# A change to a kernel

A Trainium2 kernel in raw Bass. Each change is traced through the code before it is run; then its result is given, and at the end why.

## The inputs

From the reference program:

~~~python
kernel_name = 'mk_gnn_resnorm_d1_gnn_r32_ce6c53'
~~~

The reference program's inputs, by name, type and shape:

~~~text
x: float32 [3125, 128]
src: int32 [53125]
dst: int32 [53125]
edge_attr_64: float32 [53125, 64]
L0_gnn_u: float32 [1, 4]
L0_gnn_W1: float32 [192, 128]
L0_gnn_b1: float32 [128]
L0_gnn_g1: float32 [128]
L0_gnn_be1: float32 [128]
L0_gnn_W2: float32 [256, 256]
L0_gnn_b2: float32 [256]
L0_gnn_g2: float32 [256]
L0_gnn_be2: float32 [256]
L0_gnn_Wl: float32 [256, 128]
L0_gnn_bl: float32 [128]
~~~

## The kernel

This version passes the check below. Parts that the changes do not touch are left out, as marked.

~~~python
from contextlib import ExitStack
import concourse.bass as bass
from concourse import mybir
F32 = mybir.dt.float32
BF16 = mybir.dt.bfloat16
I32 = mybir.dt.int32
ALU = mybir.AluOpType
ACT = mybir.ActivationFunctionType
AX_X = mybir.AxisListType.X
P = 128
EPS = 1e-5
TINY = 1e-20
TILES = 4
GROUP = TILES * P
U = 4
KEEP = 3
WIN = 64
BEYOND = 64
WIDE = 256
EARLY = 3
# ... lines 21 to 32 stand in the diff
    NAGG = NB * WIDE
    assert NAGG >= N + WIN and NI % 2 == 0
    CH = 4 * PN
    CHUNKS = [(c, min(CH, N - c)) for c in range(0, N, CH)]
# ... lines 37 to 45 left out
    spill = nc.dram_tensor("spill", (NI, P, TILES * F), F32, kind="Internal").ap()
    rc_dram = nc.dram_tensor("rc_dram", (N,), F32, kind="Internal").ap()
    hot_dram = nc.dram_tensor("hot_dram", (NI, P, U * TILES * WIN), BF16, kind="Internal").ap()
    ctx = ExitStack()
    with ctx:
        def sb(name, shape, dt=F32):
            return ctx.enter_context(nc.sbuf_tensor(name, shape, dt))
        def pb(name, shape):
            return ctx.enter_context(nc.psum_tensor(name, shape, F32))
        def sem(name):
            return ctx.enter_context(nc.semaphore(name))
# ... lines 57 to 71 stand in the diff
        srci = sb("srci", [P, TILES, NG], I32)
        loc = sb("loc", [P, TILES, NG])
        basei = sb("basei", [1, NG], I32)
        ident = sb("ident", [P, P])
# ... lines 76 to 78 left out
        ones = sb("ones", [P, 1])
        onesb = sb("onesb", [P, P], BF16)
        epsc = sb("epsc", [P, 1])
# ... lines 82 to 96 left out
        at = NI * KEEP * GF
# ... lines 98 to 135 left out
        assert H2 * N + NT * F + (H2 + H2 + 1) * P <= 9 * KEEP * GF and near <= (NI - 3) * KEEP * GF
        XP = 10
        XW = XP * NT
        XN = PN // XP
        XLAST = (PN - XN * XP) * NT
# ... lines 141 to 147 stand in the diff
        psS = pb("psS", [P, 512])
# ... lines 149 to 157 stand in the diff
        s_w1x = sem("w1x_loaded")
        s_w = sem("w_loaded")
# ... lines 160 to 172 left out
        s_zr = sem("zeros_ready")
        s_tab = sem("table_written")
# ... lines 175 to 192 stand in the diff
        s_onesf = sem("ones_ready")
        cnt_summed = sem("cnt_columns_summed")
# ... lines 195 to 197 left out
        s_sqrt1 = sem("bn1_sqrt")
        s_uin = sem("diag_u_ready")
# ... lines 200 to 206 stand in the diff
        s_cc = sem("counts_compact")
        s_rc = sem("reciprocals_ready")
# ... lines 209 to 246 left out
        C_SUM, C_G, C_BE, C_B1, C_M, C_Q, C_V, C_SD, C_R, C_S, C_T, C_U, C_AG = range(13)
        k2 = col[:, 14:20]
        rootc = col[:, 22:23]
        def c(i, n=1):
# ... lines 251 to 260 stand in the diff
            return isinstance(i, int) and U * i + q < back_by
        def normalise(act, b, zv, zov):
# ... lines 263 to 267 left out
        def counts_out(q):
            q.dma_start(cntc[0:PN, :], cnt[0:1, 0:N]).then_inc(s_cc, 16)
        def counts_to_dram(q):
            q.wait_ge(s_rc, 2)
            q.dma_start(rc_dram.rearrange("(p t) -> p t", t=NT), cntc[0:PN, :]).then_inc(s_rcd, 16)
        def counts_back(q, k):
# ... lines 274 to 277 left out
            q.dma_start(cnt[:, cut], rc_dram[cut].partition_broadcast(P)).then_inc(s_rcb, 16)
# ... lines 279 to 283 left out
        def general(dve, resg):
            iota0, now = giota[:, 0:WIDE], giota[:, WIDE:2 * WIDE]
            dve.tensor_copy(work[0:1, 2, 0:NG], basei[0:1, :]).then_inc(g_base, 1)
# ... lines 287 to 293 stand in the diff
            dve.tensor_tensor(loc[:, :, :], loc[:, :, :],
                              psT[0][:, 0:NG].unsqueeze(1).broadcast_to([P, TILES, NG]), ALU.add).then_inc(g_iota, 1)
            with dve.Fori(0, NI) as i:
                for q in range(U):
# ... lines 298 to 304 left out
                    with dve.Fori(0, NB) as b:
                        dve.wait_ge(g_iota, (NB + 1) * g + b + 2)
                        for j in range(TILES):
                            last = dve.tensor_scalar(ghot[:, j * WIDE:(j + 1) * WIDE], now,
                                                     loc[:, j, bass.ds(g, 1)], None, ALU.is_equal)
                        last.then_inc(g_hot, 1)
                        dve.wait_ge(g_hot, NB * g + b + 1)
                        dve.tensor_scalar(now, now, float(WIDE), None, ALU.add).then_inc(g_iota, 1)
# ... lines 313 to 316 left out
                        dve.tensor_tensor(n, n, psH[1][:, 0:WIDE], ALU.add).then_inc(g_added, 1)
                        dve.wait_ge(g_added, NB * g + b + 1)
            none = res[:, NI * KEEP * GF - NAGG:NI * KEEP * GF]
            dve.tensor_scalar(none, cnt[:, :], 0.0, None, ALU.is_equal).then_inc(g_added, 1)
            dve.wait_ge(g_added, NB * NG + 1)
            dve.sem_inc(s_masked, 1)
            dve.tensor_scalar(none, none, c(C_U), -1.0, ALU.mult, ALU.mult).then_inc(g_added, 1)
# ... lines 324 to 329 left out
        def _(sp):
# ... lines 331 to 337 left out
            sp.dma_start(w1e[0:FE, 0, :], W1[F:F + FE, :]).then_inc(s_cols, 16)
            sp.dma_start(w1e[FE:P, 1, :], W1[F:F + FE, :]).then_inc(s_cols, 16)
            sp.dma_start(w2x, W2[0:F, :]).then_inc(s_cols, 16)
            for k, v in ((C_G, g1), (C_BE, be1), (C_B1, b1)):
# ... lines 342 to 354 stand in the diff
            for part in YSAVES:
                t, n = part[0][0], sum(w for _, w in part)
# ... lines 357 to 360 left out
            for k, v in enumerate((g2, be2, b2)):
# ... lines 362 to 373 stand in the diff
                sp.dma_start((hotb, hotb2)[par][:, :, :].rearrange("p q w -> p (q w)"),
                             hot_dram[bass.ds(i, 1), :, :].rearrange("a p w -> (a p) w")
                             ).then_inc(hot_back[par], 16)
            def load_back(i):
                sp.wait_ge(m_ready, U * i + 1)
                sp.sem_inc(slot_passed, 1)
                sp.wait_ge(reload, 16 * (i + 1))
                sp.sem_inc(slot_passed, 1)
                sp.dma_start(resg(i, 0), spill[bass.ds(i + 1, 1), :, :].rearrange("a p f -> (a p) f")
                             ).then_inc(reload, 16)
# ... lines 384 to 395 left out
            def load_rest():
# ... lines 397 to 400 left out
                for a, b in CUTS:
                    sp.dma_start(xnv2[a:b, RCN * XTP:NT, :],
                                 x[RCN * XTP * PN:N, :].rearrange("(t p) f -> p t f", p=PN)[a:b]).then_inc(s_nodein, 16)
            def load_weights():
                sp.dma_start(w2, W2[F:2 * F, :]).then_inc(s_nodein, 16)
# ... lines 406 to 415 stand in the diff
                def load_step(i, par):
                    sp.wait_ge(hotf_ready, U * (i - 1))
                    sp.sem_inc(slot_passed, 1)
                    load_hot(i, par)
# ... lines 420 to 428 left out
                with sp.Fori(5, NI // 2) as k:
                    for par in range(2):
                        load_step(2 * k + par, par)
# ... lines 432 to 437 stand in the diff
                    sp.sem_inc(slot_passed, 1)
                    sp.dma_start(back, spill[bass.ds(i, 1), :, :].rearrange("a p f -> (a p) f")
# ... lines 440 to 462 left out
        def _(pool):
            pool.memset(ident[:, :], 0.0).then_inc(s_pool, 1)
# ... lines 465 to 472 left out
            pool.memset(ones[:, :], 1.0)
# ... lines 474 to 480 stand in the diff
                        bass.IndirectOffsetOnAxis(ap=srci[:, j, q:q + 1], axis=0)
                    ).then_inc(x_gathered[q], 16)
# ... lines 483 to 501 stand in the diff
                    pool.wait_ge(s_yps, len(BATCH))
# ... lines 503 to 508 left out
            def add_window(i, q):
                g = U * i + q
                base = nc.values_load(basei[0:1, bass.ds(g, 1)], engines=(mybir.EngineType.Pool,), min_val=0,
                                      max_val=N, skip_runtime_bounds_check_because="dst holds node numbers")
# ... lines 513 to 516 left out
                pool.tensor_tensor(w, w, wsum[:, q, :], ALU.add).then_inc(agg_added, 1)
# ... lines 518 to 536 left out
        def _(pe):
            pe.wait_ge(s_ident, 1)
            def spread_bases():
                pe.wait_ge(s_rowf, 2)
                pe.matmul(psT[0][:, 0:NG], drowb[0:NG, :], ident[0:NG, 0:NG], start=True, stop=True)
                pe.transpose(psT[1][0:1, 0:NG], rowst[0:NG, 2:3], ident[0:NG, 0:NG]).then_inc(s_rowt, 1)
            xtv = xt0.rearrange("f (t p) -> f t p", t=NT)
            LISTS = len(BATCH) - 1
            for b, (t0, n) in enumerate(BATCH):
# ... lines 546 to 552 left out
                for t in range(n):
                    last = pe.matmul(psH[b % 2][0:PN, t * F:(t + 1) * F], xtv[:, t0 + t, :], w1x[:, :],
                                     start=True, stop=True)
                last.then_inc(s_yps, 1)
# ... lines 557 to 588 stand in the diff
                    for j in range(TILES):
# ... lines 590 to 602 stand in the diff
                    pe.wait_ge(x_out, H2 * k)
                for h in range(H2):
# ... lines 605 to 641 stand in the diff
            wide = pe.value_load(rowi[0:1, 0:1], min_val=0, max_val=N)
            def window_sum(i, q):
# ... lines 644 to 648 left out
                for j in range(TILES):
                    n = min(WIN + BEYOND, (TILES - j) * WIN)
                    last = pe.matmul(psA[q][:, 0:n], mx[:, q, j * F:(j + 1) * F], hotf[:, q, j * WIN:j * WIN + n],
                                     start=(j == 0), stop=(j == TILES - 1))
                last.then_inc(summed, 1)
            pe.wait_ge(cnt_whole, len(COLS))
# ... lines 655 to 660 left out
            with pe.Else():
# ... lines 662 to 664 left out
                with pe.Fori(0, NG) as g:
                    with pe.Fori(0, NB) as b:
# ... lines 667 to 671 left out
                        for j in range(TILES):
                            last = pe.matmul(psH[1][:, 0:WIDE], onesf,
# ... lines 674 to 676 left out
            for h in range(H2):
                last = pe.matmul(psX[:, 2 * F + h:2 * F + h + 1], w2[:, h * P:(h + 1) * P], c(C_U), start=True,
# ... lines 679 to 691 left out
            def bias(b):
# ... lines 693 to 700 left out
            for b, (t0, n) in enumerate(BATCH):
                pe.wait_ge(s_h2r, b + 1 if b < DVE_RELU else H2 * (b + 1) - DVE_RELU)
                pe.wait_ge(s_h2rd, min(b + 1, DVE_RELU))
                for t in range(n):
                    o = BANK[b][0:PN, t * F:(t + 1) * F]
                    for h in range(H2):
                        n0 = h * N + (t0 + t) * PN
                        last = pe.matmul(o, h2r[:, n0:n0 + PN], wl[:, h * F:(h + 1) * F], start=False,
                                         stop=(t == n - 1 and h == H2 - 1))
                last.then_inc(s_ops, 1)
# ... lines 711 to 713 left out
        def _(act):
# ... lines 715 to 718 left out
            act.dma_start(dsti.bitcast(I32).rearrange("p (j g) -> p j g", j=TILES), dst).then_inc(s_rows, 16)
            for b, (t, n) in enumerate(BATCH):
                act.wait_ge(s_yps, b + 1)
                act.activation(ysb[0:PN, t * F:(t + n) * F], psH[b % 2][0:PN, 0:n * F], ACT.Copy).then_inc(s_ysb, 1)
            def x_rows_out(q):
                act.wait_ge(xg_turned, q + 1)
# ... lines 725 to 742 stand in the diff
                    act.wait_ge(x_saved, 16 * k)
                for h in range(H2):
                    act.activation(h2x[:, h * XW:h * XW + n * NT], psT[1][:, h * XW:h * XW + n * NT], ACT.Copy).then_inc(x_out, 1)
# ... lines 746 to 802 stand in the diff
                g = U * i + q
                if q == 0:
                    act.wait_ge(hot_back[par], 16 * uses)
                if not first(i, q, 4):
                    act.wait_ge(summed, g - 3)
                act.activation(hotf[:, q, :], (hotb, hotb2)[par][:, q, :], ACT.Copy).then_inc(hotf_ready, 1)
            def window_out(i, q):
# ... lines 810 to 813 left out
                act.activation(wsum[:, q, :], psA[q][:, 0:WIN], ACT.Copy).then_inc(wsum_ready, 1)
# ... lines 815 to 821 left out
            act.wait_ge(prod_ready, NG)
# ... lines 823 to 830 left out
            for n, (c0, cw) in enumerate(CHUNKS):
                act.wait_ge(s_h2, H2 * (n + 1))
# ... lines 833 to 845 left out
            def relu(n):
                c0, cw = CHUNKS[n]
                for h in range(H2 if n >= DVE_RELU else 1):
                    act.activation(h2r[:, h * N + c0:h * N + c0 + cw], h2[:, h * N + c0:h * N + c0 + cw], ACT.Relu,
                                   bias=colh[:, 12 + h:13 + h], scale=colh[:, 10 + h:11 + h]).then_inc(s_h2r, 1)
# ... lines 851 to 860 left out
        def _(dve):
            chain = [0]
            def link(ins):
                chain[0] += 1
                ins.then_inc(s_dv, 1)
# ... lines 866 to 871 left out
            dve.tensor_tensor(w1x[:, :], w1x[:, :], sgn, ALU.mult).then_inc(s_wsgn, 1)
# ... lines 873 to 878 left out
            dve.tensor_tensor(rowst[0:NG, 2:3], rowst[0:NG, 1:2], rowst[0:NG, 0:1], ALU.subtract).then_inc(s_rowf, 1)
            dve.wait_ge(s_cols, 16 * 6)
            for a in range(2):
                last = dve.tensor_tensor(w1e[:, a, :], w1e[:, a, :], sgn, ALU.mult)
            last.then_inc(s_wsgn, 1)
            link(dve.tensor_scalar(c(C_AG), c(C_G), 0.0, 2.0, ALU.is_ge, ALU.mult))
            link(dve.tensor_scalar(c(C_AG), c(C_AG), -1.0, None, ALU.add))
            link(dve.tensor_tensor(c(C_B1), c(C_B1), c(C_AG), ALU.mult))
            link(dve.tensor_tensor(c(C_AG), c(C_G), c(C_AG), ALU.mult))
            link(dve.tensor_scalar(c(C_AG), c(C_AG), TINY, None, ALU.max))
# ... lines 889 to 895 stand in the diff
            link(dve.tensor_reduce(rowc[0:1, 0:1], psT[1][0:1, 0:NG], AX_X, ALU.max))
            dve.tensor_copy(lows, psT[0][0:1, 0:NG])
            link(dve.tensor_copy(basei[0:1, :], psT[0][0:1, 0:NG]))
            link(dve.tensor_tensor(highs, psT[1][0:1, 0:NG], lows, ALU.add))
            dve.memset(col[:, C_M:C_M + 1], 0.0).then_inc(s_idx, 1)
            link(dve.tensor_tensor(highs[:, 0:NG - U], highs[:, 0:NG - U], lows[:, U:NG], ALU.subtract))
# ... lines 902 to 979 stand in the diff
            dve.wait_ge(s_ups, 1)
            def maxes(i, q):
                g = U * i + q
                if not first(i, q, 4):
# ... lines 984 to 986 left out
                else:
                    dve.wait_ge(reload, 16 * (i + 1))
                    hin = back if isinstance(i, int) and i == 0 else resg(i - 1, 0)
                dve.tensor_tensor(tiles(mx[:, q, :]), tiles(hin), negu, ALU.max).then_inc(m_ready, 1)
# ... lines 991 to 996 stand in the diff
                sum_step(0)
                dve.wait_ge(agg_set, 2)
                dve.tensor_scalar(agg[:, :], agg[:, :], c(C_U), -1.0, ALU.mult, ALU.mult).then_inc(agg_set, 1)
# ... lines 1000 to 1006 left out
            dve.tensor_scalar(w2, w2, c(C_S), None, ALU.mult).then_inc(s_w2s, 1)
# ... lines 1008 to 1013 left out
            for n, (c0, cw) in enumerate(CHUNKS):
                for h in range(H2):
# ... lines 1016 to 1018 left out
                    dve.tensor_tensor(hc, BANK[k % len(BANK)][:, 0:cw], hc, ALU.add).then_inc(s_h2, 1)
                dve.wait_ge(s_h2, H2 * n + 1)
# ... lines 1021 to 1042 left out
            for h in range(H2):
                last = dve.scalar_tensor_tensor(out=colh[:, 12 + h:13 + h], in0=colh[:, 14 + h:15 + h],
# ... lines 1045 to 1068 left out
            def row_stats(b):
                t0, n = BATCH[b]
                dve.wait_ge(s_z, b + 1)
                for t in range(t0, t0 + n):
                    ins = dve.bn_stats(b3[:, t, :], zv[:, t, :])
                ins.then_inc(s_rst, 1)
            def join_stats(b):
                t0, n = BATCH[b]
                dve.wait_ge(s_rst, b + 1)
                for t in range(t0, t0 + n):
                    ins = dve.bn_aggr(m3[:, t, :], b3[:, t, :])
# ... lines 1080 to 1106 left out
_INS = ['x', 'src', 'dst', 'edge_attr_64', 'L0_gnn_W1', 'L0_gnn_b1', 'L0_gnn_g1', 'L0_gnn_be1', 'L0_gnn_W2',
        'L0_gnn_b2', 'L0_gnn_g2', 'L0_gnn_be2', 'L0_gnn_Wl', 'L0_gnn_bl']
def kernel(**inputs):
# ... lines 1110 to 1115 left out
    x, src, dst, ea = (given[name] for name in _INS[:4])
    N, F = x.shape
    E, FE = ea.shape
    NT = 25
    NG = -(-E // GROUP)
    def whole_groups(a, fill):
        return np.concatenate([a, np.full((NG * GROUP - E,) + a.shape[1:], fill, a.dtype)])
    src, dst, ea = whole_groups(src, N), whole_groups(dst, N), whole_groups(ea, 0)
    laid = {
        'x': x,
        'x_turned': x.reshape(N // NT, NT, F).transpose(2, 1, 0),
# ... lines 1127 to 1133 stand in the diff
        a = np.ascontiguousarray(a)
        arrays[f"in_{name}"] = a
        args.append(nc.dram_tensor(f"in_{name}", a.shape, mybir.dt.from_np(a.dtype), kind="ExternalInput").ap())
    shape = inputs['x'].shape
# ... lines 1138 to 1141 left out
~~~

## The check

Each version is built for the chip and then run in the instruction-level simulator with its race detector on. The run must end, and the outputs must be finite and agree with the reference within bounds. A version can fail by a data race, a semaphore race, a deadlock, NaN or inf, wrong values, a read of memory that it has not written, or a refusal by the build. The simulator fills memory that was never written with NaN and refuses most reads of bytes that still belong to an earlier tile. The race detector takes semaphore waits and drains, with what follows from them, as order. Queue order serves between TensorE's matmuls and transposes, except in the row-tile case below; on another engine it does not order a compute instruction's write after an earlier compute instruction's read, whatever the distance. It also counts as data races, when nothing orders them, two engines on one PSUM bank and 32-partition quadrant, reads included; two matmuls from different row tiles of one tiling mode into one bank and quadrant; and two Pool instructions in which different Q7 cores both read or both write the same 16 partitions, the cores being counted from each operand's start partition. A wait on an engine's compute instruction covers its earlier compute instructions. Most reads of SBUF or PSUM bytes last written under another tensor's name are refused, padding included.

## Change 1, to the kernel above

~~~diff
--- before.py
+++ after.py
@@ -21,12 +21,12 @@
 QUAD = 32
 def gnn_kernel(nc, E, x, xt, src, dst, dst_rows, ea, W1, b1, g1, be1, W2, b2, g2, be2, Wl, bl, out):
     N, F = x.shape
-    NG, FE = ea.shape[0], ea.shape[1] // 2
+    NI, FE = ea.shape[0], ea.shape[1] // 2
     H2 = W2.shape[1] // P
     NT = 25
     PN = N // NT
-    NI = NG // U
-    assert F == P and FE * 2 == P and NT * PN == N and NG == NI * U and H2 == 2
+    NG = NI * U
+    assert F == P and FE * 2 == P and NT * PN == N and H2 == 2
     assert (NG - 1) * GROUP < E <= NG * GROUP
     YROWS = 25 * P
     NB = (N + WIDE) // WIDE
@@ -57,15 +57,18 @@
         GF = TILES * F
         res = sb("res", [P, NI * KEEP * GF])
         work = sb("work", [P, 6, GF])
-        away = work[:, 0, :]
-        sq = work[:, 4:6, :]
+        away = [work[:, 0, :], work[:, 1, :]]
+        folded = work[:, 3, 2 * F:3 * F]
+        gdiag = work[:, 3, 3 * F:4 * F]
         mx = work[:, 0:4, :]
         onesf = work[:, 3, F:2 * F]
         back = work[:, 4, :]
         work2 = sb("work2", [P, 4, TILES * WIN])
-        eat = work2
+        eat = [work2[:, :, :].rearrange("p q e -> p (q e)"), work[:, 4:6, :].rearrange("p a f -> p (a f)")]
         hotf = work2
         hotb = sb("hotb", [P, U, TILES * WIN], BF16)
+        hotb1 = work[:, 2, :].bitcast(BF16).rearrange("p (q w) -> p q w", q=U)
+        hot = [hotb, hotb1]
         hotb2 = work[:, 5, :].bitcast(BF16).rearrange("p (q w) -> p q w", q=U)
         agg = sb("agg", [P, NAGG])
         cnt = sb("cnt", [P, NAGG])
@@ -141,7 +144,7 @@
         w2x = agg[:, 0:H2 * P]
         h2x = agg[:, 3 * GF:3 * GF + H2 * XW]
         xgt = [agg[:, (1 + k) * GF:(2 + k) * GF] for k in range(2)]
-        assert H2 * XW <= 512 and XLAST and XN + 1 <= (NI * KEEP * GF - N) // (KEEP * GF) - 1
+        assert H2 * XW <= 512 and XLAST and XN % 2 == 0 and XN + 1 <= (NI * KEEP * GF - N) // (KEEP * GF) - 1
         psT = [pb(f"psT{i}", [P, 512]) for i in range(2)]
         psH = [pb(f"psH{i}", [P, GF]) for i in range(2)]
         psC = [pb(f"psC{i}", [P, GF]) for i in range(2)]
@@ -149,9 +152,10 @@
         psX = pb("psX", [P, 512])
         psA = [psH[0], psH[1], psC[0], psC[1]]
         psP = [psH[0], psH[1], psT[0], psC[1]]
+        gram = psX[:, 0:F]
         negu = psX[:, 0:F].unsqueeze(1).broadcast_to([P, TILES, F])
         COLS = [(k, min(512, NAGG - k)) for k in range(0, NAGG, 512)]
-        psK = [psT[1], psC[0], psH[0], psH[1]]
+        psK = [psT[1], psC[0], psH[0]]
         assert NG <= P and WIN * U <= 512
         BANK = [psT[0], psT[1], psS] + psA
         s_x = [sem(f"x_loaded{k}") for k in range(len(XLOADS))]
@@ -175,18 +179,17 @@
         x_ps = sem("w2_x_psum")
         x_out = sem("w2_x_copied")
         x_saved = sem("w2_x_saved")
-        ea_loaded = [sem(f"ea_loaded{i}") for i in range(U)]
+        ea_loaded = [sem(f"ea_loaded{i}") for i in range(2)]
         prod_ready = sem("ea_product_ready")
-        gathered = [sem(f"gathered{i}") for i in range(U)]
+        gathered = [[sem(f"gathered{p}_{i}") for i in range(U)] for p in range(2)]
         x_gathered = [sem(f"x_rows_gathered{i}") for i in range(EARLY)]
         xg_turned = sem("x_rows_turned")
         xg_copied = sem("x_rows_copied")
         h_ready = sem("h_ready")
-        sq_ready = sem("sq_ready")
         h_summed = sem("h_summed")
-        sq_summed = sem("sq_summed")
+        grammed = sem("gram_added")
         s_folded = sem("sums_folded")
-        spilled = sem("spilled")
+        spilled = [sem(f"spilled{p}") for p in range(2)]
         hotb_ready = sem("hotb_ready")
         cnt_ps = sem("cnt_psum_ready")
         cnt_placed = sem("cnt_rows_placed")
@@ -200,7 +203,7 @@
         s_ups = sem("u_spread")
         reload = sem("group_back")
         slot_passed = sem("slot_passed")
-        hot_saved = sem("hot_saved")
+        hot_saved = [sem(f"hot_saved{p}") for p in range(2)]
         hot_back = [sem(f"hot_back{i}") for i in range(2)]
         sums_over = sem("sums_over")
         s_masked = sem("edgeless_marked")
@@ -251,10 +254,8 @@
             return col[:, i:i + n]
         def resg(i, q):
             return res[:, bass.ds((i * KEEP + q) * GF, GF)]
-        def slot(i, q):
-            return resg(i, q) if q < KEEP else away
-        def sq_fold(k):
-            return sq[:, 0, k * F:(k + 1) * F]
+        def slot(i, par, q):
+            return resg(i, q) if q < KEEP else away[par]
         def tiles(g):
             return g.rearrange("p (j f) -> p j f", j=TILES)
         def first(i, q, back_by):
@@ -287,7 +288,7 @@
             dve.wait_ge(agg_set, 2)
             dve.memset(agg[:, :], 0.0)
             dve.memset(cnt[:, :], 0.0)
-            dve.wait_ge(hot_saved, 16 * NI)
+            dve.wait_ge(hot_back[0], 16)
             for k in range(WIDE // WIN):
                 dve.tensor_scalar(giota[:, k * WIN:(k + 1) * WIN], iota[:, :], float(k * WIN), None, ALU.add)
             dve.wait_ge(g_base, 2)
@@ -342,13 +343,14 @@
                 sp.dma_start(c(k), v.rearrange("(p a) -> p a", a=1)).then_inc(s_cols, 16)
             sp.wait_ge(s_zr, 1)
             sp.dma_start(ytab[N:YROWS, :], zeros[0:YROWS - N, :]).then_inc(s_tab, 16)
-            def load_ea(i, q):
-                if not first(i, q, U):
-                    sp.wait_ge(prod_ready, U * i + q - U + 1)
-                sp.dma_start(eat[:, q, :], ea[bass.ds(i * U + q, 1), :, :].rearrange("g p e -> (g p) e")
-                             ).then_inc(ea_loaded[q], 16)
-            for q in range(U):
-                load_ea(0, q)
+            def load_ea(i, par):
+                if not first(i, 0, 2 * U):
+                    sp.wait_ge(prod_ready, U * (i - 1))
+                sp.dma_start(eat[par], ea[bass.ds(i, 1), :, :].rearrange("i p e -> (i p) e")).then_inc(ea_loaded[par], 16)
+            def spill_out(i, par):
+                sp.wait_ge(h_ready, U * i + U)
+                sp.dma_start(spill[bass.ds(i, 1), :, :].rearrange("a p f -> (a p) f"), away[par]).then_inc(spilled[par], 16)
+            load_ea(0, 0)
             yv = ytab[0:N, :].rearrange("(p t) f -> p t f", t=NT)
             ysv = ysb[0:PN, :].rearrange("p (t f) -> p t f", t=NT)
             done = 0
@@ -362,12 +364,16 @@
                 for h in range(H2):
                     sp.dma_start(k2[:, 2 * k + h:2 * k + h + 1],
                                  v[h * P:(h + 1) * P].rearrange("(p a) -> p a", a=1)).then_inc(s_nodein, 16)
-            with sp.Fori(1, NI) as i:
-                for q in range(U):
-                    load_ea(i, q)
-            sp.wait_ge(spilled, 16 * NI)
-            sp.wait_ge(hot_saved, 16 * NI)
-            sp.wait_ge(s_folded, 3)
+            load_ea(1, 1)
+            load_ea(2, 0)
+            with sp.Fori(0, NI // 2 - 2) as k:
+                for par in range(2):
+                    spill_out(2 * k + par, par)
+                    load_ea(2 * k + par + 3, 1 - par)
+            spill_out(NI - 4, 0)
+            load_ea(NI - 1, 1)
+            spill_out(NI - 3, 1)
+            spill_out(NI - 2, 0)
             sp.wait_ge(s_wide, 1)
             wide = sp.value_load(rowi[0:1, 0:1], min_val=0, max_val=N)
             def load_hot(i, par):
@@ -406,10 +412,16 @@
                 sp.dma_start(wl.rearrange("p (k c) -> p k c", k=H2), Wl.rearrange("(k p) c -> p k c", k=H2)
                              ).then_inc(s_nodein, 16)
                 sp.dma_start(blr[0:PN, :], bl.partition_broadcast(PN)).then_inc(s_nodein, 16)
+            sp.wait_ge(spilled[0], 8 * NI)
+            for p in range(2):
+                sp.wait_ge(hot_saved[p], 8 * NI)
+            sp.wait_ge(cnt_ps, NI - 1)
+            load_hot(0, 0)
+            sp.wait_ge(prod_ready, NG)
+            sp.dma_start(back, spill[0, :, :]).then_inc(reload, 16)
+            load_hot(1, 1)
+            spill_out(NI - 1, 1)
             with sp.If(wide < WIN):
-                load_hot(0, 0)
-                sp.dma_start(back, spill[0, :, :]).then_inc(reload, 16)
-                load_hot(1, 1)
                 load_back(0)
                 sp.wait_ge(cnt_whole, len(COLS))
                 counts_out(sp)
@@ -432,6 +444,7 @@
                         load_nodes(k - 5, par)
                 load_rest()
             with sp.Else():
+                sp.wait_ge(reload, 16)
                 sp.dma_start(back, spill[0, :, :]).then_inc(g_back, 16)
                 with sp.Fori(1, NI) as i:
                     sp.wait_ge(g_m, U * i)
@@ -474,7 +487,7 @@
             pool.memset(epsc[:, :], EPS)
             pool.drain().then_inc(s_set, 1)
             def gather_x(q):
-                rows = slot(0, q)
+                rows = slot(0, 0, q)
                 for j in range(TILES):
                     pool.indirect_dma_start(
                         rows[:, j * F:(j + 1) * F], None, x,
@@ -483,19 +496,19 @@
             def gather(i, q):
                 g = U * i + q
                 if i >= 2:
-                    pool.wait_ge(h_ready, g - U + 1)
-                if q == KEEP and i:
-                    pool.wait_ge(spilled, 16 * i)
-                    pool.wait_ge(sq_ready, g - U + 1)
-                    pool.wait_ge(h_summed, g - U + 1)
+                    pool.wait_ge(h_ready, g - 2 * U + 1)
+                if q == KEEP and i >= 2:
+                    pool.wait_ge(spilled[i % 2], 16 * (i // 2))
+                    pool.wait_ge(grammed, g - 2 * U + 1)
+                    pool.wait_ge(h_summed, g - 2 * U + 1)
                 if (i + 1) * KEEP * GF > NI * KEEP * GF - N and q == 0:
                     pool.wait_ge(x_ps, XN + 1)
-                rows = res[:, (i * KEEP + q) * GF:(i * KEEP + q + 1) * GF] if q < KEEP else away
+                rows = res[:, (i * KEEP + q) * GF:(i * KEEP + q + 1) * GF] if q < KEEP else away[i % 2]
                 for j in range(TILES):
                     pool.indirect_dma_start(
                         rows[:, j * F:(j + 1) * F], None, ytab,
                         bass.IndirectOffsetOnAxis(ap=srci[:, j, g:g + 1], axis=0)
-                    ).then_inc(gathered[q], 16)
+                    ).then_inc(gathered[i % 2][q], 16)
             pool.wait_ge(s_src, 16)
             for q in range(EARLY):
                 if q == EARLY - 1:
@@ -557,32 +570,47 @@
             pe.wait_ge(s_idx, 1)
             pe.wait_ge(s_set, 1)
             pe.wait_ge(s_wsgn, 2)
-            def product(i, q):
+            def product(i, par, nth, q):
                 g = U * i + q
-                pe.wait_ge(ea_loaded[q], 16 * (i + 1))
-                if not first(i, q, U):
-                    pe.wait_ge(h_ready, g - U + 1)
+                if q == 0:
+                    pe.wait_ge(ea_loaded[par], 16 * nth)
+                pe.wait_ge(h_ready, g - U + 1)
                 for b in range(2):
-                    last = pe.matmul(psP[q][:, b * 2 * F:(b + 1) * 2 * F], eat[:, q, b * P:(b + 1) * P],
+                    last = pe.matmul(psP[q][:, b * 2 * F:(b + 1) * 2 * F], ea_cols(par, q, b),
                                      w1e[:, :, :].rearrange("p a f -> p (a f)"), start=True, stop=True)
                 last.then_inc(prod_ready, 1)
+            def ea_cols(par, q, b):
+                at = (q * 2 + b) * P
+                return eat[par][:, at:at + P]
+            def gram_step(i, par, q):
+                g = U * i + q
+                last_one = isinstance(i, int) and g == NG - 1
+                pe.wait_ge(h_ready, g + 1)
+                for j in range(TILES):
+                    h = slot(i, par, q)[:, j * F:(j + 1) * F]
+                    ins = pe.matmul(gram, h, h, start=(first(i, q, 1) and j == 0), stop=(last_one and j == TILES - 1))
+                    if last_one:
+                        last = pe.matmul(psT[0][:, 0:1], h, ones[:, :], start=False, stop=(j == TILES - 1))
+                ins.then_inc(grammed, 1)
+                if last_one:
+                    last.then_inc(s_folded, 1)
             def turn_first(q):
                 if q < EARLY:
                     pe.wait_ge(x_gathered[q], 64)
                     if q >= 2:
                         pe.wait_ge(xg_copied, q - 1)
                     for j in range(TILES):
-                        last = pe.transpose(psC[q % 2][:, j * P:(j + 1) * P], slot(0, q)[:, j * F:(j + 1) * F],
+                        last = pe.transpose(psC[q % 2][:, j * P:(j + 1) * P], slot(0, 0, q)[:, j * F:(j + 1) * F],
                                             ident[:, :])
                     last.then_inc(xg_turned, 1)
             def product_first(q):
-                pe.wait_ge(ea_loaded[q], 16)
                 if q == 0:
+                    pe.wait_ge(ea_loaded[0], 16)
                     pe.wait_ge(s_ysb, len(BATCH))
                 if q == 2:
                     pe.wait_ge(s_idx, 1)
                 for b in range(2):
-                    last = pe.matmul(psP[q][:, b * 2 * F:(b + 1) * 2 * F], eat[:, q, b * P:(b + 1) * P],
+                    last = pe.matmul(psP[q][:, b * 2 * F:(b + 1) * 2 * F], ea_cols(0, q, b),
                                      w1e[:, :, :].rearrange("p a f -> p (a f)"), start=(b == 0), stop=(q >= EARLY and b == 1))
                 if q < EARLY:
                     pe.wait_ge(xg_copied, q + 1)
@@ -590,13 +618,13 @@
                         last = pe.matmul(psP[q][:, j * F:(j + 1) * F], xgt[q % 2][:, j * P:(j + 1) * P], w1x[:, :],
                                          start=False, stop=(j == TILES - 1))
                 last.then_inc(prod_ready, 1)
-            def counts(i):
+            def counts(i, par):
                 pe.wait_ge(hotb_ready, U * (i + 1))
                 if not (isinstance(i, int) and i == 0):
-                    pe.wait_ge(cnt_placed, U * i)
+                    pe.wait_ge(cnt_placed, i)
                 for j in range(TILES):
                     last = pe.matmul(psC[0][:, 0:U * WIN].rearrange("p (q w) -> p q w", q=U), onesb[:, :],
-                                     hotb[:, :, j * WIN:(j + 1) * WIN], start=(j == 0), stop=(j == TILES - 1))
+                                     hot[par][:, :, j * WIN:(j + 1) * WIN], start=(j == 0), stop=(j == TILES - 1))
                 last.then_inc(cnt_ps, 1)
             def x_product(k, n):
                 if not (isinstance(k, int) and k == 0):
@@ -605,37 +633,37 @@
                     last = pe.matmul(psT[1][:, h * XW:h * XW + n * NT].rearrange("o (p t) -> o p t", t=NT), w2x[:, h * P:(h + 1) * P],
                                      xtv[:, :, bass.ds(k * XP, n)].rearrange("f t p -> f p t"), start=True, stop=True)
                 last.then_inc(x_ps, 1)
-            def edge_step(i):
+            def edge_step(i, par, nth):
                 for q in range(U):
-                    product(i, q)
-                counts(i)
+                    product(i, par, nth, q)
+                    gram_step(i - 1, 1 - par, q)
+                counts(i, par)
             turn_first(0)
             for q in range(U):
                 if q < U - 1:
                     turn_first(q + 1)
                 product_first(q)
-            counts(0)
+            counts(0, 0)
             x_product(0, XP)
-            edge_step(1)
-            with pe.Fori(2, XN + 1) as i:
-                x_product(i - 1, XP)
-                edge_step(i)
-            x_product(XN, PN - XN * XP)
-            with pe.Fori(XN + 1, NI) as i:
-                edge_step(i)
-            pe.wait_ge(cnt_placed, NG)
+            edge_step(1, 1, 1)
+            for i in range(2, NI):
+                if i <= XN + 1:
+                    x_product(i - 1, XP if i <= XN else PN - XN * XP)
+                edge_step(i, i % 2, i // 2 + 1)
+            pe.wait_ge(cnt_placed, NI)
             pe.wait_ge(s_onesf, 1)
             pe.wait_ge(x_out, H2 * (XN + 1))
-            pe.wait_ge(h_ready, NG - 2)
+            pe.wait_ge(h_ready, NG - U + 1)
             for n, (c0, cw) in enumerate(COLS):
                 if n >= len(psK):
                     pe.wait_ge(cnt_whole, n - len(psK) + 1)
                 pe.matmul(psK[n % len(psK)][:, 0:cw], onesf, cnt[:, c0:c0 + cw], start=True, stop=True
                           ).then_inc(cnt_summed, 1)
-            for k in range(2):
-                pe.wait_ge(s_folded, k + 1)
-                last = pe.matmul(psT[0][:, k:k + 1], sq_fold(k), ones[:, :], start=True, stop=True)
-            last.then_inc(s_folded, 1)
+            for q in range(U - 1):
+                gram_step(NI - 1, 1, q)
+            pe.wait_ge(s_folded, 1)
+            pe.matmul(psT[0][:, 0:1], folded, ones[:, :], start=True, stop=False)
+            gram_step(NI - 1, 1, U - 1)
             pe.wait_ge(s_uin, 1)
             pe.matmul(psX[:, 0:F], onesf, work[:, 3, 0:F], start=True, stop=True).then_inc(s_ups, 1)
             pe.wait_ge(s_wide, 1)
@@ -725,18 +753,10 @@
                 if q >= 2:
                     act.wait_ge(prod_ready, q - 1)
                 act.activation(xgt[q % 2], psC[q % 2][:, :], ACT.Copy).then_inc(xg_copied, 1)
-            def squares(i, q):
-                g = U * i + q
-                act.wait_ge(h_ready, g + 1)
-                if q == KEEP:
-                    act.dma_start(spill[bass.ds(i, 1), :, :].rearrange("a p f -> (a p) f"), away).then_inc(spilled, 16)
-                elif q == KEEP - 1:
-                    act.wait_ge(hotb_ready, U * i + U)
-                    act.dma_start(hot_dram[bass.ds(i, 1), :, :].rearrange("a p w -> (a p) w"),
-                                  hotb[:, :, :].rearrange("p q w -> p (q w)")).then_inc(hot_saved, 16)
-                if not first(i, q, 2):
-                    act.wait_ge(sq_summed, g - 1)
-                act.activation(sq[:, q % 2, :], slot(i, q), ACT.Square).then_inc(sq_ready, 1)
+            def hot_out(i, par):
+                act.wait_ge(hotb_ready, U * i + U)
+                act.dma_start(hot_dram[bass.ds(i, 1), :, :].rearrange("a p w -> (a p) w"),
+                              hot[par][:, :, :].rearrange("p q w -> p (q w)")).then_inc(hot_saved[par], 16)
             def x_product_out(k, n):
                 act.wait_ge(x_ps, k + 1)
                 if not (isinstance(k, int) and k == 0):
@@ -746,57 +766,40 @@
                 act.wait_ge(x_out, H2 * (k + 1))
                 act.dma_start(h2x_dram[:, :, bass.ds(k * XW, n * NT)],
                               h2x.rearrange("p (h c) -> p h c", h=H2)[:, :, 0:n * NT]).then_inc(x_saved, 16)
-            def counts_out_row(i):
-                bases = [nc.values_load(basei[0:1, bass.ds(U * i + q, 1)], engines=(mybir.EngineType.Activation,),
-                                        min_val=0, max_val=N,
-                                        skip_runtime_bounds_check_because="dst holds node numbers") for q in range(U)]
-                act.wait_ge(cnt_ps, i + 1)
-                if not (isinstance(i, int) and i == 0):
-                    act.wait_ge(cnt_placed, U * i)
-                for q in range(U):
-                    r = QUAD * q
-                    act.activation(cnt[r:r + 1, bass.ds(bases[q], WIN)], psC[0][r:r + 1, q * WIN:(q + 1) * WIN],
-                                   ACT.Copy).then_inc(cnt_placed, 1)
             def whole_counts(n):
                 c0, cw = COLS[n]
                 act.wait_ge(cnt_summed, n + 1)
                 act.activation(cnt[:, c0:c0 + cw], psK[n % len(psK)][:, 0:cw], ACT.Copy).then_inc(cnt_whole, 1)
-            def edge_step(i, k=None, n=XP):
-                for q in range(U):
-                    if isinstance(i, int) and i == 0 and q + 1 < EARLY:
-                        x_rows_out(q + 1)
-                    squares(i, q)
-                    if q == 0 and not (isinstance(i, int) and i == 0):
-                        counts_out_row(i - 1)
-                    if isinstance(i, int) and i == NI - 1 and q == 0:
-                        counts_out_row(i)
-                    if isinstance(i, int) and i == NI - 1 and q in (1, 2):
-                        for m in range(0, 3) if q == 1 else range(3, len(COLS)):
-                            whole_counts(m)
-                    if q == 0 and k is not None:
-                        x_product_out(k, n)
-            x_rows_out(0)
-            edge_step(0)
+            for q in range(EARLY):
+                x_rows_out(q)
+            hot_out(0, 0)
             act.wait_ge(s_tab, TAB)
             act.wait_ge(s_idx, 1)
-            edge_step(1, 0)
-            with act.Fori(2, XN + 1) as i:
-                edge_step(i, i - 1)
-            edge_step(XN + 1, XN, PN - XN * XP)
-            with act.Fori(XN + 2, NI - 1) as i:
-                edge_step(i)
-            edge_step(NI - 1)
+            x_product_out(0, XP)
+            hot_out(1, 1)
+            with act.Fori(1, XN // 2) as k:
+                for par in range(2):
+                    x_product_out(2 * k + par - 1, XP)
+                    hot_out(2 * k + par, par)
+            for i in (XN, XN + 1):
+                x_product_out(i - 1, XP if i == XN else PN - XN * XP)
+                hot_out(i, i % 2)
+            with act.Fori(XN // 2 + 1, NI // 2) as k:
+                for par in range(2):
+                    hot_out(2 * k + par, par)
+            for n in range(len(COLS)):
+                whole_counts(n)
             def mark_edgeless(half):
                 if half == 0:
                     act.wait_ge(cnt_whole, len(COLS))
                     act.wait_ge(x_saved, 16 * (XN + 1))
                 cut = slice(half * NAGG // 2, (half + 1) * NAGG // 2)
                 act.activation(agg[:, cut], cnt[:, cut], ACT.Relu, bias=ones[:, :], scale=-1.0).then_inc(agg_set, 1)
+            mark_edgeless(0)
+            mark_edgeless(1)
             act.activation(rootc, epsc[:, :], ACT.Sqrt)
             act.wait_ge(s_bn1, 4)
-            act.activation(c(C_SD), c(C_V), ACT.Sqrt).then_inc(s_sqrt1, 1)
-            mark_edgeless(0)
-            mark_edgeless(1)
+            act.activation(c(C_SD), c(C_V), ACT.Sqrt, bias=epsc[:, :]).then_inc(s_sqrt1, 1)
             act.wait_ge(s_wide, 1)
             wide = act.value_load(rowi[0:1, 0:1], min_val=0, max_val=N)
             def hot_rows(i, q, par, uses):
@@ -889,7 +892,6 @@
             link(dve.reciprocal(c(C_T), c(C_AG)))
             link(dve.tensor_tensor(c(C_T), c(C_T), c(C_BE), ALU.mult))
             dve.memset(psS[:, :], 0.0)
-            dve.memset(psX[:, :], 0.0)
             dve.wait_ge(s_rowt, 1)
             link(dve.tensor_tensor(loc[:, :, :], loc[:, :, :], psT[0][:, 0:NG].unsqueeze(1).broadcast_to([P, TILES, NG]),
                                    ALU.subtract))
@@ -902,78 +904,84 @@
             link(dve.tensor_reduce(rowc[0:1, 1:2], highs[:, 0:NG - U], AX_X, ALU.max))
             link(dve.tensor_scalar(rowc[0:1, 1:2], rowc[0:1, 1:2], float(WIN), rowc[0:1, 0:1], ALU.add, ALU.max))
             dve.tensor_copy(rowi[0:1, 0:1], rowc[0:1, 1:2]).then_inc(s_wide, 1)
-            def onehot_b(i, q):
+            def onehot_b(i, par, nth, q):
                 g = U * i + q
-                if q == 0 and not (isinstance(i, int) and i == 0):
-                    dve.wait_ge(cnt_ps, i)
-                    dve.wait_ge(hot_saved, 16 * i)
-                dve.tensor_tensor(hotb[:, q, :].rearrange("p (j w) -> p j w", j=TILES),
+                if q == 0 and not first(i, 0, 2 * U):
+                    dve.wait_ge(cnt_ps, i - 1)
+                    dve.wait_ge(hot_saved[par], 16 * (nth - 1))
+                dve.tensor_tensor(hot[par][:, q, :].rearrange("p (j w) -> p j w", j=TILES),
                                   iota[:, :].unsqueeze(1).broadcast_to([P, TILES, WIN]),
                                   loc[:, :, bass.ds(g, 1)].broadcast_to([P, TILES, WIN]), ALU.is_equal).then_inc(hotb_ready, 1)
-            def make_h(i, q):
+            def make_h(i, par, nth, q):
                 g = U * i + q
                 dve.wait_ge(prod_ready, g + 1)
                 if isinstance(i, int) and i == 0 and q < EARLY:
-                    dve.tensor_copy(slot(i, q), psP[q][:, :]).then_inc(h_ready, 1)
+                    dve.tensor_copy(slot(i, par, q), psP[q][:, :]).then_inc(h_ready, 1)
                     return
-                dve.wait_ge(gathered[q], 64 * i if q < EARLY else 64 * (i + 1))
-                dve.tensor_tensor(slot(i, q), psP[q][:, :], slot(i, q), ALU.add).then_inc(h_ready, 1)
-            def sum_h(i, q):
+                dve.wait_ge(gathered[par][q], 64 * (nth - 1) if par == 0 and q < EARLY else 64 * nth)
+                dve.tensor_tensor(slot(i, par, q), psP[q][:, :], slot(i, par, q), ALU.add).then_inc(h_ready, 1)
+            def sum_h(i, par, q):
                 g = U * i + q
                 dve.wait_ge(h_ready, g + 1)
                 if not first(i, q, 1):
                     dve.wait_ge(h_summed, g)
-                dve.tensor_tensor(psS[:, :], slot(i, q), psS[:, :], ALU.add).then_inc(h_summed, 1)
-            def sum_sq(i, q):
-                g = U * i + q
-                dve.wait_ge(sq_ready, g + 1)
-                if not first(i, q, 1):
-                    dve.wait_ge(sq_summed, g)
-                dve.tensor_tensor(psX[:, :], sq[:, q % 2, :], psX[:, :], ALU.add).then_inc(sq_summed, 1)
-            def fold(k, ps):
-                dve.tensor_reduce(sq_fold(k), ps[:, :].rearrange("p (j f) -> p f j", j=TILES), AX_X, ALU.add
-                                  ).then_inc(s_folded, 1)
-            def edge_step(i):
+                dve.tensor_tensor(psS[:, :], slot(i, par, q), psS[:, :], ALU.add).then_inc(h_summed, 1)
+            def place_counts(i):
+                bases = [nc.values_load(basei[0:1, bass.ds(U * i + q, 1)], engines=(mybir.EngineType.DVE,),
+                                        min_val=0, max_val=N,
+                                        skip_runtime_bounds_check_because="dst holds node numbers") for q in range(U)]
+                dve.wait_ge(cnt_ps, i + 1)
+                if not (isinstance(i, int) and i == 0):
+                    dve.wait_ge(cnt_placed, i)
                 for q in range(U):
-                    make_h(i, q)
-                    if isinstance(i, int) and i == NI - 1:
-                        for k in range(1, U if q == 0 else 0):
-                            onehot_b(i, k)
-                    elif q < U - 1:
-                        onehot_b(i, q + 1)
-                    else:
-                        onehot_b(i + 1, 0)
-                    sum_h(i, q)
+                    r = QUAD * q
+                    last = dve.tensor_copy(cnt[r:r + 1, bass.ds(bases[q], WIN)],
+                                           psC[0][r:r + 1, q * WIN:(q + 1) * WIN])
+                last.then_inc(cnt_placed, 1)
+            def edge_step(i, par, nth):
+                for q in range(U):
+                    make_h(i, par, nth, q)
+                    if not (isinstance(i, int) and i == NI - 1):
+                        onehot_b(i + 1, 1 - par, nth + par, q)
                     if isinstance(i, int) and U * i + q == NG - 1:
-                        dve.wait_ge(h_summed, NG)
-                        dve.wait_ge(sq_summed, NG - 1)
-                        fold(0, psS)
-                    sum_sq(i, q)
+                        break
+                    sum_h(i, par, q)
+                    if q == (0 if isinstance(i, int) and i == NI - 1 else 1):
+                        place_counts(i)
+                    if isinstance(i, int) and i == NI - 1 and q == U - 2:
+                        dve.wait_ge(h_summed, NG - 1)
+                        dve.tensor_reduce(folded, psS[:, :].rearrange("p (j f) -> p f j", j=TILES), AX_X, ALU.add
+                                          ).then_inc(s_folded, 1)
             dve.wait_ge(s_set, 1)
             dve.wait_ge(s_idx, 1)
-            onehot_b(0, 0)
-            edge_step(0)
-            with dve.Fori(1, NI - 1) as i:
-                edge_step(i)
-            edge_step(NI - 1)
-            dve.wait_ge(sq_summed, NG)
-            fold(1, psX)
+            for q in range(U):
+                onehot_b(0, 0, 1, q)
+            edge_step(0, 0, 1)
+            edge_step(1, 1, 1)
+            with dve.Fori(1, NI // 2 - 1) as k:
+                for par in range(2):
+                    edge_step(2 * k + par, par, k + 1)
+            edge_step(NI - 2, 0, NI // 2)
+            edge_step(NI - 1, 1, NI // 2)
             def bn(ins):
                 bnc[0] += 1
                 ins.then_inc(s_bn1, 1)
                 dve.wait_ge(s_bn1, bnc[0])
             bnc = [0]
-            dve.wait_ge(s_folded, 3)
-            bn(dve.tensor_scalar(c(C_M, 2), psT[0][:, 0:2], 1.0 / E, None, ALU.mult))
-            bn(dve.tensor_tensor(c(C_V), c(C_M), c(C_M), ALU.mult))
-            bn(dve.tensor_tensor(c(C_V), c(C_Q), c(C_V), ALU.subtract))
-            bn(dve.tensor_scalar(c(C_V), c(C_V), 0.0, EPS, ALU.max, ALU.add))
+            dve.wait_ge(grammed, NG)
+            bn(dve.scalar_tensor_tensor(out=gdiag, in0=gram, scalar=1.0 / E, in1=ident[:, :], op0=ALU.mult,
+                                        op1=ALU.mult))
+            dve.wait_ge(s_folded, 2)
+            dve.tensor_scalar(c(C_M), psT[0][:, 0:1], 1.0 / E, None, ALU.mult)
+            bn(dve.tensor_reduce(c(C_Q), gdiag, AX_X, ALU.add))
+            bn(dve.scalar_tensor_tensor(out=c(C_V), in0=c(C_M), scalar=c(C_M), in1=c(C_Q), op0=ALU.mult,
+                                        op1=ALU.subtract))
+            bn(dve.tensor_scalar(c(C_V), c(C_V), -1.0, 0.0, ALU.mult, ALU.max))
             bn(dve.tensor_tensor(c(C_M), c(C_M), c(C_B1), ALU.add))
             bn(dve.tensor_tensor(c(C_M), c(C_B1), c(C_M), ALU.subtract))
             dve.wait_ge(s_sqrt1, 1)
             bn(dve.scalar_tensor_tensor(out=c(C_U), in0=c(C_T), scalar=c(C_SD), in1=c(C_M), op0=ALU.mult,
                                         op1=ALU.add))
-            dve.wait_ge(spilled, 16 * NI)
             dve.tensor_scalar(work[:, 3, 0:F], ident[:, :], c(C_U), -1.0, ALU.mult, ALU.mult).then_inc(s_uin, 1)
             bn(dve.reciprocal(c(C_R), c(C_SD)))
             bn(dve.tensor_tensor(c(C_S), c(C_R), c(C_AG), ALU.mult))
@@ -991,6 +999,9 @@
             def sum_step(i):
                 for q in range(U):
                     maxes(i, q)
+            for p in range(2):
+                dve.wait_ge(spilled[p], 8 * NI)
+                dve.wait_ge(hot_saved[p], 8 * NI)
             dve.wait_ge(s_wide, 1)
             wide = dve.value_load(rowi[0:1, 0:1], min_val=0, max_val=N)
             with dve.If(wide < WIN):
@@ -1127,7 +1138,7 @@
         'src': src.reshape(NG, P, TILES).transpose(1, 2, 0),
         'dst': dst.reshape(NG, P, TILES).transpose(1, 2, 0),
         'dst_rows': dst.reshape(NG, GROUP),
-        'edge_attr': ea.reshape(NG, P, 2, 2, FE).transpose(0, 3, 4, 2, 1).reshape(NG, 2 * FE, 2 * P),
+        'edge_attr': ea.reshape(NG // U, U, P, 2, 2, FE).transpose(0, 4, 5, 1, 3, 2).reshape(NG // U, 2 * FE, U * 2 * P),
     }
     laid.update((name, given[name]) for name in _INS[4:])
     for name, a in laid.items():
~~~

### Trace

1. The diff, in order.
 - Header: `NI = ea.shape[0]`, `NG = NI * U`.
 - Buffers: `away` doubles (work 0, 1); `folded` and `gdiag` in work 3; `eat` becomes two buffers (work2, work 4:6); `hotb1` in work 2; `psK` drops psH[1]; `gram` in psX.
 - Semaphores: `gathered`, `spilled`, `hot_saved` and `ea_loaded` split by parity; `sq_*` removed; `grammed` added.
 - SP: one edge load per i, takes over spills, and the first reloads move before the `If`.
 - Pool: gather waits reach two groups back.
 - PE: gram matmuls, unrolled loop.
 - ACT: loses squares and count placement, keeps hot saves and x products, moves `mark_edgeless`.
 - DVE: one-hot rows a group ahead, `place_counts`, the fold, new variance arithmetic.
 - Host: `edge_attr` layout.

2. Does the host layout match? Axes (i, u, p, c2, c3, fe) become rows (c3, fe) and columns (u, c2, p). `at = (q * 2 + b) * P` picks u=q, c2=b, as the old per-group rows did. A row holds 4*2*128 = 1024 floats; work2 and work 4:6 each hold 1024 per partition. Equal.

3. Edge loads. `load_ea(2, 0)` waits prod_ready 4, `load_ea(3, 1)` waits 8, `load_ea(NI-1, 1)` waits U*(NI-2). Each means the products two groups back are finished. The loop ends at load NI-2, and NI-1 follows explicitly. PE waits `16 * nth` at q=0 with nth = i//2+1. Could SP hold PE up? Load i+3 waits only for h of group i and products of i+2, neither needing load i+3. No cycle.

4. Spills. `spill_out(0,0)` waits h_ready 4. Gather(2,3) waits `spilled[0]` 16, grammed 4 and h_summed 4, covering the DMA, PE and DVE readers of away[0]. A second spill of one parity needs h from that gather, so two never share the semaphore in flight. Totals are NI/2*16 = 8*NI. SP reads spill[0] after spilled[0]; `load_back(0)` reads spill[1] after m_ready 1, which DVE raises only after waiting for both totals.

5. Gather semaphores. For i=2, q=0, DVE waits 64*(2-1)=64, since x_gathered served i=0; for i=1 it waits 64; for q=3, i=2 it waits 128. Pool waits h_ready g-2U+1 before reusing the semaphore, so the prior wait has passed.

6. One-hot buffers. `edge_step(1,1,1)` calls `onehot_b(2,0,2,q)`, which waits cnt_ps 1 and hot_saved[0] 16: both readers of hotb are done. In the middle, at step i, cnt_ps i and the save of i-1 are needed. PE reaches counts(i-1) with h only up to group i-2; ACT reaches hot_out(i-1) after x_product_out(i-2), whose matmul precedes step i-1. No cycle.

7. Counts. `place_counts(i)` at q=1 waits cnt_ps i+1. PE reaches counts(i) after product(i,3) and gram(i-1,3), needing h_ready U*i, and hotb_ready U*(i+1), produced a step earlier. The next counts waits cnt_placed i+1, so PE and DVE never share psC[0]. DVE reads one row per quadrant, which is legal. First rows placed in cnt: DVE has waited s_set and s_idx. ACT used to place rows after `act.wait_ge(s_tab, TAB)`; DVE places group 0 with no such wait. Would that DMA source, `zeros`, lie in cnt? Its definition is left out, so this stays open as a risk, not a finding.

8. Gram. `start` is set only at g=0, j=0, and nothing else writes psX during accumulation, so the Trainium skill's PSUM rule (`first_mm` clears a bank's bits, later matmuls add) gives one sum over NG groups. The last step grams q 0..2, then `folded` opens psT[0] with start, then the four h matmuls add group NG-1. Is psT[0] free? gram q=2 waited h_ready NG-1, after DVE read psP[2]. The `folded` sum holds groups up to NG-2, with h_summed NG-1 waited; the `break` skips the last group, which PE adds. No double count.

9. Whole counts use psT[1], psC[0], psH[0]. PE waits x_out, cnt_placed NI and h_ready NG-U+1, which frees psP[0]. psH[1] and psC[1] may still be live and are no longer in psK. Chunk n waits cnt_whole n-2, right for three banks.

10. Variance. bn 1 is gdiag (one PSUM input, one SBUF), 2 the row sum, 3 is M*M-Q, 4 its negation clamped at 0; ACT's `s_bn1` 4 matches, and `bias=epsc` restores EPS. C_M's write has no increment, but the wait on bn 2 covers it. E excludes padding: zero attributes and a zero row give h=0.

11. Reuse. mx covers away, hotb1, onesf, folded and gdiag; DVE has waited grammed, s_ups, spilled, hot_saved and cnt_ps NI before writing it. hotb reload waits cnt_ps NI-1 and hot_saved; back and hotb2, over eat[1], wait prod_ready NG. hotf over eat[0] follows hot_back[0], itself after the products of NI-2.

12. ACT loop: for XN=12, k=1..5 covers i=2..11, then 12 and 13 by hand, then from 14 on; every i once. `mark_edgeless` still waits x_saved and cnt_whole. Gather near the end waits x_ps XN+1, kept ahead by the assert. In the `Else` branch some aliases are left out.

13. No printed line yields a fault. The riskiest new access is DVE's cnt write in step 0, ordered by s_set/s_idx and cnt_ps, with the unseen place of `zeros` the main doubt; early setup users of work 1, 2, 4 and 5 are also unseen. Expected: the version passes, with a data race the likeliest alternative.

Verdict before the run: it passes the check (chance of passing: 66 in 100).

### Result

The version passed the check. It also gave the right result on a Trainium2 chip.

## Why change 1 passed

A near version failed with a semaphore race:

~~~text
SemaphoreRace: Activation (I-3607) increments semaphore 158:hot_saved from 16 to 32 and is not ordered after DVE (I-4090)'s wait for it >= 16, which can be met by Activation (I-3598) (incremented it to 16) and also by this update: on hardware the wait may pass after either.
~~~

From that version to this one (the hunks that bear on the fault; 6 others are left out):

~~~diff
--- before.py
+++ after.py
@@ -204,5 +204,5 @@
         reload = sem("group_back")
         slot_passed = sem("slot_passed")
-        hot_saved = sem("hot_saved")
+        hot_saved = [sem(f"hot_saved{p}") for p in range(2)]
         hot_back = [sem(f"hot_back{i}") for i in range(2)]
         sums_over = sem("sums_over")
@@ -756,5 +757,5 @@
                 act.wait_ge(hotb_ready, U * i + U)
                 act.dma_start(hot_dram[bass.ds(i, 1), :, :].rearrange("a p w -> (a p) w"),
-                              hot[par][:, :, :].rearrange("p q w -> p (q w)")).then_inc(hot_saved, 16)
+                              hot[par][:, :, :].rearrange("p q w -> p (q w)")).then_inc(hot_saved[par], 16)
             def x_product_out(k, n):
                 act.wait_ge(x_ps, k + 1)
@@ -942,5 +943,5 @@
                     make_h(i, par, nth, q)
                     if not (isinstance(i, int) and i == NI - 1):
-                        onehot_b(i + 1, 1 - par, q)
+                        onehot_b(i + 1, 1 - par, nth + par, q)
                     if isinstance(i, int) and U * i + q == NG - 1:
                         break
@@ -955,5 +956,5 @@
             dve.wait_ge(s_idx, 1)
             for q in range(U):
-                onehot_b(0, 0, q)
+                onehot_b(0, 0, 1, q)
             edge_step(0, 0, 1)
             edge_step(1, 1, 1)
~~~

The place most easily broken is the completion count of the hot-row saves. With two buffers, `hot_out(i, par)` waits only for `hotb_ready`, so the save of group i+1 can be issued while the save of group i is in flight.

In the near version both added to one `hot_saved`. DVE's wait on it, whose line in the near version is not printed, asks for 16, and the message says that 16 can be met by Activation (I-3598) or also by the update of I-3607, which is not ordered after that wait. That the two saves are those of groups 0 and 1 is likely; the message gives only ids. The DMA page states the same rule: two DMAs in flight sharing one semaphore can fill each other's count.

Here `.then_inc(hot_saved[par], 16)` gives each buffer its own count. The next save of one parity waits `hotb_ready` of rows that DVE writes only after `dve.wait_ge(hot_saved[par], 16 * (nth - 1))`, so it cannot precede that wait. `spilled[par]` is split likewise: Pool waits `16 * (i // 2)` before refilling `away[i % 2]`, and the next spill of that parity needs the h made from that gather.

The trace in hindsight. The forecast was right. Step 4 made the decisive argument for `spilled`: "two never share the semaphore in flight". Step 6 covered `hot_saved` only as buffer reuse, with the right numbers (cnt_ps 1, hot_saved[0] 16), and did not ask whether two saves could meet one wait.

Step 9 is false in saying that psC[1] is "no longer in psK": the old list was `[psT[1], psC[0], psH[0], psH[1]]`, so psC[1] was never there; only psH[1] left. Step 3 is false in saying that load i+3 waits for the products of i+2: `sp.wait_ge(prod_ready, U * (i - 1))` for load i+3 asks for U * (i + 2), which is the products up to group i+1, two groups back; its conclusion of no cycle stands.

Step 7's doubt about `zeros`, step 12's `Else` aliases and step 13's early users of work rested on left-out lines. The result settles them for the path that the check ran; whether it took the `Else` branch is not shown. Step 12's XN=12 is this kernel's value, `PN // XP` with PN = 125 and XP = 10.

To carry over. When a buffer with a DMA completion semaphore is doubled, check that each buffer has its own semaphore, or that the next DMA's increment on a shared one is ordered, for every wait that it could meet, after that wait or after the increments that the wait counted.
